# A change to a kernel

A Trainium2 kernel in raw Bass. Each change is traced through the code before it is run; then its result is given, and at the end why.

## The inputs

From the reference program:

~~~python
kernel_name = 'mk_decoder_preln_d2_seqx_r8_1fea44'
~~~

The reference program's inputs, by name, type and shape:

~~~text
x: float32 [4, 256, 256]
ctx_1024: float32 [4, 256, 128]
L0_attn_Wq: float32 [256, 256]
L0_attn_Wk: float32 [64, 256]
L0_attn_Wv: float32 [64, 256]
L0_attn_Wo: float32 [256, 256]
L0_xattn_in_proj_w: float32 [256, 128]
L0_xattn_conv_w: float32 [256, 1, 4]
L0_xattn_conv_b: float32 [256]
L0_xattn_x_proj_w: float32 [40, 256]
L0_xattn_dt_proj_w: float32 [256, 8]
L0_xattn_dt_proj_b: float32 [256]
L0_xattn_A_log: float32 [256, 16]
L0_xattn_D: float32 [256]
L0_ffn_gate_w: float32 [704, 256]
L0_ffn_up_w: float32 [704, 256]
L0_ffn_down_w: float32 [256, 704]
L0_ffn_gate_s: float32 [704]
L0_ffn_up_s: float32 [704]
L0_ffn_down_s: float32 [256]
L1_attn_w_qkv: float32 [3072, 256]
L1_attn_w_o: float32 [256, 2048]
L1_attn_qn_g: float32 [128]
L1_attn_qn_b: float32 [128]
L1_attn_kn_g: float32 [128]
L1_attn_kn_b: float32 [128]
L1_xattn_in_proj_w: float32 [256, 128]
L1_xattn_conv_w: float32 [256, 4]
L1_xattn_conv_b: float32 [256]
L1_xattn_x_proj_w: float32 [40, 256]
L1_xattn_dt_proj_w: float32 [256, 8]
L1_xattn_dt_proj_b: float32 [256]
L1_xattn_A_log: float32 [256, 16]
L1_xattn_D: float32 [256]
L1_ffn_Wr: float32 [32, 256]
L1_ffn_br: float32 [32]
L1_ffn_W1: float32 [32, 128, 256]
L1_ffn_W2: float32 [32, 256, 128]
L1_ffn_Ws1: float32 [256, 256]
L1_ffn_Ws2: float32 [256, 256]
~~~

## The kernel

This version passes the check below. Parts that the changes do not touch are left out, as marked.

~~~python
from contextlib import ExitStack
import concourse.bass as bass
import numpy as np
from concourse import mybir
F32 = mybir.dt.float32
BF16 = mybir.dt.bfloat16
F32R = mybir.dt.float32r
I32 = mybir.dt.int32
ALU = mybir.AluOpType
ACT = mybir.ActivationFunctionType
AX = mybir.AxisListType
P = 128
B, S, HID = 4, 256, 256
T = B * S
NT = T // P
HC = HID // P
DM, DI, DS, DC, DR = 128, 256, 16, 4, 8
DT = DI // P
H0, KV0, D0, WIN0 = 8, 2, 32, 64
REP0 = H0 // KV0
NQK0 = (H0 + KV0) * D0
NQKV0 = NQK0 + KV0 * D0
SCORE0 = 256.0 / (D0 ** 0.5) / 30.0
SOFTCAP = 30.0
W0 = P + WIN0
INTER = 704
NI = (INTER + P - 1) // P
H1, KV1, D1 = 16, 4, 128
REP1 = H1 // KV1
NQ1, NK1 = H1 * D1, KV1 * D1
E, G, KG, K, M, SH = 32, 8, 4, 6, 128, 256
EPG = E // G
ROUTE_SCALE = 2.5
SB_LOADS = 2
WRING = 4
PK_IN = 0
PK_CW = PK_IN + DI
PK_CB = PK_CW + DC * DI
PK_DB = PK_CB + DT
# ... lines 40 to 46 stand in the diff
def mlen(i):
    return min(P, INTER - i * P)
class Chain:
    def __init__(self, eng, sem):
        self.eng, self.sem, self.n = eng, sem, 0
    def step(self, ins):
        self.n += 1
        ins.then_inc(self.sem, 1)
        return self.n
    def wait(self, mark=None):
        self.eng.wait_ge(self.sem, self.n if mark is None else mark)
    def link(self, ins):
        self.step(ins)
        self.wait()
def build(nc, io, out):
    ctx = ExitStack()
    with ctx:
        def sb(name, shape, dt=F32):
            return ctx.enter_context(nc.sbuf_tensor(name, shape, dt))
        def sem(name):
            return ctx.enter_context(nc.semaphore(name))
        X = sb("X", [P, NT, HID])
        H = sb("H", [P, NT, HID])
        hT = sb("hT", [P, HC, T])
        ctxp = sb("ctxp", [P, B, S + DC - 1])
        pkb = sb("pkb", [P, PK_N])
        pk = [pkb, pkb]
        skip = sb("skip", [P, 2, DT])
        dtw = [sb(f"dtw{l}", [DR, DI]) for l in range(2)]
        LW = [pk[l][:, PK_CW:PK_CW + DC * DI].rearrange("p (k n) -> p k n", k=DC) for l in range(2)]
        scan_base = nc.sbuf_base
        DEL = sb("DEL", [P, DT, T])
        DU = sb("DU", [P, DT, T])
        ACC = sb("ACC", [P, DT, T])
        U = ACC
        dA = [sb(f"dA{s}", [P, DT, T]) for s in range(2)]
        hS = [sb(f"hS{s}", [P, DT, T]) for s in range(2)]
        BCb = [sb(f"BCb{s}", [P, 2, T]) for s in range(SB_LOADS)]
        def split(name, place, shape):
            return nc.alloc_sbuf_tensor_at(name, shape, F32R, offset=scan_base + place * DT * T * 4)
        hTh, hTl = split("hTh", 0, [P, HC, T]), split("hTl", 1, [P, HC, T])
        MHh, MHl = split("MHh", 2, [P, 2, T]), split("MHl", 3, [P, 2, T])
        Wh, Wl = split("Wh", 4, [P, WRING, 512]), split("Wl", 5, [P, WRING, 512])
        negA = sb("negA", [P, DT * DS])
        cbh = sb("cbh", [P, DT])
        ident = sb("ident", [P, P])
        identb = sb("identb", [P, P], BF16)
        mask0 = sb("mask0", [P, W0 + P], BF16)
        mask1 = sb("mask1", [P, 3 * P], BF16)
        tabs = sb("tabs", [P, 6, 2, D1])
        lnst = sb("lnst", [P, NT, 6])
        lnmv = sb("lnmv", [P, NT, 2])
        lnve = sb("lnve", [P, NT])
        lnrs = sb("lnrs", [P, NT])
        mhalf = sb("mhalf", [P, NT])
        WA = sb("WA", [P, H1 * HID])
        WGU = WA[:, 0:HC * 2 * INTER].rearrange("p (c n) -> p c n", c=HC)
        WO1 = WA[:, 0:H1 * HID].rearrange("p (h n) -> p h n", h=H1)
        fsc = sb("fsc", [P, 3, NI])
        dsc = sb("dsc", [P, HID])
        WB = sb("WB", [P, HC, NQ1 + 2 * NK1])
        WQKV0 = WB[:, 0, 0:HC * NQKV0].rearrange("p (c n) -> p c n", c=HC)
        WO0 = WB[:, 0, HC * NQKV0:HC * NQKV0 + HC * HID].rearrange("p (c n) -> p c n", c=HC)
        WE = [WB[:, 0, 512 * s:512 * s + 512] for s in range(WRING)]
        WS = [WB[:, 1, 512 * s:512 * s + 512] for s in range(2)]
        WRT = WB[:, 1, 1024:1024 + HC * E].rearrange("p (c e) -> p c e", c=HC)
        BR = WB[0:E, 1, 1024 + HC * E:1024 + HC * E + 1]
        wmean = sb("wmean", [P, HC, H1 + KV1])
        arena = sb("arena", [P, 48 * 256])
        kb = 256
        def ar(k0, n):
            return arena[:, int(k0 * kb):int(k0 * kb) + n]
        Q0 = ar(0, NT * NQKV0).rearrange("p (t n) -> p t n", t=NT)
        RA = ar(12, NT * NQK0).rearrange("p (t n) -> p t n", t=NT)
        RB = ar(22, NT * NQK0).rearrange("p (t n) -> p t n", t=NT)
        SQ0 = ar(12, NT * NQKV0)
# ... lines 123 to 182 left out
        bc_dram = nc.dram_tensor("bc_dram", [2, DS, 2, T], F32, kind="Internal").ap()
# ... lines 184 to 189 left out
        names = """act_chain dve_chain pool_chain init lw_ready conv_mm conv_tanh u_ready xdbl_mm xdbl_copied bc_stored
            dtpre_mm sp_abs sp_exp sp_ln delta_ready du_ready acc_ready da_cols_zero da_ready dbu_ready scan_done c_dve c_pool ssm_acc
            ln_mv ln_rstd ln_h ln_tr_mm ln_tr_act ln_tr_dve qkv0_mm qkv0_copied rope0_cos rope0_sin rope0_add rope0_mean rope0_rot rope0_sq rope0_rs rope0_done v0_ready k4_ready tr0_mm tr0_copied
            s0_mm s0_tanh s0_exp pv0_mm pv0_copied pv0_tr at0_den at0_ready a_tr_mm a_tr_act a_tr_dve o0_mm x_new fsc_ready gate_tanh gate_y gate_mm nega_exp nega_ready pt0_fill
            f_mm f_tanh f_hid fd_mm wdn_ready w1_mean w1_centered tabs_ready job_mm job_sq job_rot job_sum job_rstd job_add job_rope
# ... lines 195 to 208 left out
        def _(sp):
# ... lines 210 to 221 left out
            def load_bc(g):
                sp.wait_ge(s["bc_stored"], 16 * (g // DS + 1))
# ... lines 224 to 227 left out
                src = bc_dram[g // DS, g % DS].rearrange("r t -> (r t)").partition_broadcast(P)
# ... lines 229 to 240 left out
            for g in range(SB_LOADS, DS):
# ... lines 242 to 247 left out
            for g in range(DS, 2 * DS):
                load_bc(g)
            sp.wait_ge(s["job_mm"], len(JOB))
# ... lines 251 to 256 left out
                sp.dma_start(WE[e], io["we"][e]).then_inc(ld_we[e], 16)
            sp.wait_ge(s["gate_stored"], 16)
            for e in range(WRING):
                sp.dma_start(GB[e], gate_dram[e].partition_broadcast(P)).then_inc(ld_gb[e], 16)
            with sp.Fori(1, E // WRING, 1) as i:
                for k in range(WRING):
                    sp.wait_ge(s["m_lo"], WRING * i + (k - WRING + 3))
                    sp.dma_start(WE[k], io["we"][bass.ds(WRING * i + k, 1)].rearrange("a p n -> (a p) n")).then_inc(ld_we[k], 16)
                    sp.dma_start(GB[k], gate_dram[bass.ds(WRING * i + k, 1)].rearrange("a t -> (a t)").partition_broadcast(P)).then_inc(ld_gb[k], 16)
            for hf in range(2):
                sp.wait_ge(s["x_new"], XN_GATE1 + 1 + hf)
                sp.dma_start(outr[:, 4 * hf:4 * hf + 4, :], X[:, 4 * hf:4 * hf + 4, :]).then_inc(s["out_done"], 16)
            sp.wait_ge(s["out_done"], 32)
        @block.gpsimd
        def _(pool):
            gp = nc.gpsimd
            ch = Chain(pool, s["pool_chain"])
            gp.memset(mhalf[:], -0.5).then_inc(s["init"], 1)
            floor = float(np.exp(np.float32(-SOFTCAP)))
            gp.memset(PT0[0][:, :, 0, W0:S], floor).then_inc(s["pt0_fill"], 1)
            gp.memset(PT0[0][:, :, 1, 0:P], floor).then_inc(s["pt0_fill"], 1)
            pool.wait_ge(s["init"], 1)
            def ln_rstd(L):
                for hf in range(2):
                    z = slice(4 * hf, 4 * hf + 4)
                    pool.wait_ge(s["ln_mv"], NT * L + 4 * hf + 4)
                    ch.link(gp.tensor_scalar(lnve[:, z], lnmv[:, z, 1], 1e-5, None, ALU.add))
                    gp.tensor_tensor(lnrs[:, z], lnve[:, z], mhalf[:, z], ALU.pow).then_inc(s["ln_rstd"], 1)
            def zero_cols(l, slot):
                if slot == 0:
                    pool.wait_ge(s["bc_stored"], 16 * (l + 1))
                    pool.wait_ge(s["dtpre_mm"], DT * (l + 1))
                else:
                    pool.wait_ge(s["delta_ready"], l + 1)
                gp.memset(dA[slot][:].rearrange("p d (b s) -> p (d b) s", b=B)[:, :, 0:1], 0.0).then_inc(s["da_cols_zero"], 1)
            def ssm_step(l, n):
                g = DS * l + n
                h = hS[g % 2]
                cb = BCb[g % SB_LOADS][:, 1, :]
                if n in C_ON_DVE[l]:
                    pool.wait_ge(s["c_dve"], c_step(g)[1])
                else:
                    pool.wait_ge(s["scan_done"], g + 1)
                    pool.wait_ge(ld_bc[g % SB_LOADS], 16 * (g // SB_LOADS + 1))
                    gp.tensor_tensor(h[:], h[:], cb.unsqueeze(1).broadcast_to([P, DT, T]), ALU.mult).then_inc(s["c_pool"], 1)
                    pool.wait_ge(s["c_pool"], c_step(g)[1])
                if n == 0:
                    pool.wait_ge(s["acc_ready"], l + 1)
                if g:
                    pool.wait_ge(s["ssm_acc"], g)
                gp.tensor_tensor(ACC[:], ACC[:], h[:], ALU.add).then_inc(s["ssm_acc"], 1)
            ln_rstd(0)
            zero_cols(0, 0)
            pool.wait_ge(s["qkv0_copied"], NT)
            pool.wait_ge(ld["rope0"], 32)
            for hf in range(2):
                for x in range(2):
                    pick = lambda a, y: tb0(a)[:, :, hf, :].rearrange("p b (n d) -> p b n d", d=D0)[:, :, :, 16 * y:16 * y + 16]
                    sn = sin0[:, hf, :].rearrange("p (n d) -> p n d", d=D0)[:, :, 16 * x:16 * x + 16]
                    gp.tensor_tensor(pick(RB, x), pick(QK0, 1 - x), sn.unsqueeze(1).broadcast_to([P, B, H0 + KV0, 16]),
                                     ALU.mult).then_inc(s["rope0_sin"], 1)
                    if hf == 0 and x == 1:
                        zero_cols(0, 1)
            pool.wait_ge(s["rope0_sin"], 4)
            pool.wait_ge(s["rope0_cos"], 1)
            gp.tensor_tensor(QK0, RA, RB, ALU.add).then_inc(s["rope0_add"], 1)
            ssm_step(0, 0)
            pool.wait_ge(s["rope0_mean"], 1)
            gp.tensor_tensor(QKV0, QKV0, heads0(st0[:, 0, :]), ALU.subtract).then_inc(s["rope0_rot"], 1)
            ssm_step(0, 1)
            pool.wait_ge(s["rope0_rs"], 1)
            gp.tensor_tensor(QKV0, QKV0, heads0(st0[:, 2, :]), ALU.mult).then_inc(s["rope0_done"], 1)
            pool.wait_ge(s["rope0_done"], 1)
            gp.memset(PT0[1][:, :, 0, W0:S], floor).then_inc(s["pt0_fill"], 1)
            gp.memset(PT0[1][:, :, 1, 0:P], floor).then_inc(s["pt0_fill"], 1)
# ... lines 332 to 344 stand in the diff
                gp.tensor_tensor(w, w, wmean[:, c, :].unsqueeze(2).broadcast_to([P, H1 + KV1, D1]), ALU.add).then_inc(s["w1_centered"], 1)
            zero_cols(1, 0)
            zero_cols(1, 1)
            step = iter(range(DS))
# ... lines 349 to 355 stand in the diff
                ch.link(gp.tensor_scalar(st[:, 1, :], st[:, 0, :], 1.0 / D1, 1e-5, ALU.mult, ALU.add))
                gp.tensor_tensor(st[:, 2, :], st[:, 1, :], mhalf[:], ALU.pow).then_inc(s["job_rstd"], 1)
                pool.wait_ge(s["job_rot"], 3 * (j + 1))
                gp.tensor_tensor(job_a(j), job_a(j), job_b(j), ALU.add).then_inc(s["job_add"], 1)
            left = DS - SSM1_IN_FFN
# ... lines 361 to 366 stand in the diff
            ln_rstd(5)
            def w_low(x, src):
                slot = x % WRING
                gp.tensor_tensor(Wl[:, slot, :], src, Wh[:, slot, :].bitcast(F32), ALU.subtract).then_inc(s["w_lo"], 1)
            def hid_low(p):
                gp.tensor_tensor(MHl[:, p, :], MH[p], MHh[:, p, :].bitcast(F32), ALU.subtract).then_inc(s["m_lo"], 1)
            for x in range(2):
                pool.wait_ge(s["w_hi"], x + 1)
                w_low(x, WS[x])
            pool.wait_ge(s["h_hi"], 2)
            z = slice(512, 1024)
            gp.tensor_tensor(hTl[:, :, z], hT[:, :, z], hTh[:, :, z].bitcast(F32), ALU.subtract).then_inc(s["h_lo_pool"], 1)
            for x in range(2, 4):
                pool.wait_ge(s["w_hi"], x + 1)
                w_low(x, WE[x - 2])
            for x in range(2):
                pool.wait_ge(s["m_hi"], x + 1)
                hid_low(x)
            with pool.Fori(0, E // WRING - 1, 1) as i:
                for k in range(WRING):
                    pool.wait_ge(s["w_hi"], WRING * i + (k + 5))
                    w_low(k, WE[(k + 2) % WRING])
                    pool.wait_ge(s["m_hi"], WRING * i + (k + 3))
                    hid_low(k % 2)
            for e in range(E - WRING, E):
                if e + 2 < E:
                    pool.wait_ge(s["w_hi"], e + 5)
                    w_low(e, WE[(e + 2) % WRING])
                pool.wait_ge(s["m_hi"], e + 3)
                hid_low(e % 2)
        @block.scalar
        def _(act):
            sc = nc.scalar
            ch = Chain(act, s["act_chain"])
            def conv_tanh(l, d):
                act.wait_ge(s["conv_mm"], DT * l + d + 1)
                act.wait_ge(s["lw_ready"], l + 1)
                c0 = CONV_BANK[l] + 2 * d
                if l:
                    act.wait_ge(s["da_ready"], 2 * DS)
                sc.activation(DEL[:, d, :], ps[:, c0:c0 + 2, :].rearrange("p a b -> p (a b)"), ACT.Tanh,
                              bias=cbh[:, d:d + 1], scale=0.5).then_inc(s["conv_tanh"], 1)
            def xdbl_copy(l):
                act.wait_ge(s["xdbl_mm"], l + 1)
                c0 = CONV_BANK[l]
                sc.copy(dA[0][0:DR + 2 * DS, 0, :], ps[0:DR + 2 * DS, c0:c0 + 2, :].rearrange("p a b -> p (a b)")).then_inc(s["xdbl_copied"], 1)
                act.wait_ge(s["xdbl_copied"], l + 1)
                act.dma_start(bc_dram[l].rearrange("n r t -> (n r) t"), dA[0][DR:DR + 2 * DS, 0, :]).then_inc(s["bc_stored"], 16)
            def softplus(l):
                for d in range(DT):
                    act.wait_ge(s["dtpre_mm"], DT * l + d + 1)
                    c0 = CONV_BANK[l] + 2 * d
                    sc.activation(hS[0][:, d, :], ps[:, c0:c0 + 2, :].rearrange("p a b -> p (a b)"), ACT.Abs,
                                  bias=pk[l][:, PK_DB + d:PK_DB + d + 1]).then_inc(s["sp_abs"], 1)
                act.wait_ge(s["sp_abs"], DT * (l + 1))
                sc.activation(hS[0][:], hS[0][:], ACT.Exp, scale=-1.0).then_inc(s["sp_exp"], 1)
            def softplus_ln(l):
                act.wait_ge(s["sp_exp"], l + 1)
                sc.activation(dA[1][:], hS[0][:], ACT.Ln, bias=1.0).then_inc(s["sp_ln"], 1)
            def neg_a(l):
                act.wait_ge(ld[f"pk{l}"], 48 - 16 * l)
                if l:
                    act.wait_ge(s["da_ready"], 2 * DS)
                sc.activation(negA[:], pk[l][:, PK_A:PK_A + DT * DS], ACT.Exp).then_inc(s["nega_exp"], 1)
                act.wait_ge(s["nega_exp"], l + 1)
                sc.mul(negA[:], negA[:], -1.0).then_inc(s["nega_ready"], 1)
            def ssm_step(l, n):
                g = DS * l + n
                if n == 0:
                    act.wait_ge(s["delta_ready"], l + 1)
                    act.wait_ge(s["nega_ready"], l + 1)
                if n < 2:
                    act.wait_ge(s["da_cols_zero"], 2 * l + n + 1)
                if n >= 2:
                    act.wait_ge(s["scan_done"], g - 1)
                for d in range(DT):
                    o = bands(dA[g % 2][:, d, :])[:, :, 1:S]
                    sc.activation(o, bands(DEL[:, d, :])[:, :, 1:S], ACT.Exp,
                                  scale=negA[:, d * DS + n:d * DS + n + 1]).then_inc(s["da_ready"], 1)
# ... lines 446 to 459 left out
            step = iter(range(DS))
            def steps_to(n):
                for k in step:
                    ssm_step(0, k)
# ... lines 464 to 510 left out
            steps_to(DS - 1)
# ... lines 512 to 522 left out
            step = iter(range(DS))
            for j in range(2 * NI):
# ... lines 525 to 537 left out
                if j in FFN_SSM_AT:
                    ssm_step(1, next(step))
            for n in step:
                if n < SSM1_IN_FFN:
                    ssm_step(1, n)
# ... lines 543 to 549 left out
            def job_copy(b, i, x):
                j = JOB[b, i]
# ... lines 552 to 583 left out
            for kind, a in ATT1_PLAN:
# ... lines 585 to 591 left out
                elif kind == "sq":
                    job_sq(JOB[a])
# ... lines 594 to 601 left out
                elif kind == "da":
                    ssm_step(1, a)
# ... lines 604 to 657 left out
        def _(dve):
            v = nc.vector
            ch = Chain(dve, s["dve_chain"])
            def lw(l):
# ... lines 662 to 664 left out
                ch.step(v.tensor_scalar(cbh[:], pk[l][:, PK_CB:PK_CB + DT], 0.5, None, ALU.mult))
# ... lines 666 to 668 left out
            def u_half(l, d):
                dve.wait_ge(s["conv_tanh"], DT * l + d + 1)
                c0 = CONV_BANK[l] + 2 * d
                return ch.step(v.tensor_scalar(DU[:, d, :], ps[:, c0:c0 + 2, :].rearrange("p a b -> p (a b)"),
# ... lines 673 to 676 left out
            def delta_max(l):
                for d in range(DT):
                    dve.wait_ge(s["sp_abs"], DT * l + d + 1)
                    c0 = CONV_BANK[l] + 2 * d
                    ch.step(v.tensor_scalar(DEL[:, d, :], ps[:, c0:c0 + 2, :].rearrange("p a b -> p (a b)"),
                                            pk[l][:, PK_DB + d:PK_DB + d + 1], 0.0, ALU.add, ALU.max))
            def delta_round(l):
# ... lines 684 to 687 left out
                ch.step(v.tensor_tensor(DEL[:], DEL[:], hS[1][:], ALU.subtract))
# ... lines 689 to 700 left out
            def ssm_dbu(l, n):
                g = DS * l + n
# ... lines 703 to 709 left out
            def ssm_scan(l, n):
                g = DS * l + n
# ... lines 712 to 716 left out
                if n in C_ON_DVE[l]:
                    dve.wait_ge(s["scan_done"], g + 1)
                    v.tensor_tensor(h[:], h[:], bcb[:, 1:2, :].broadcast_to([P, DT, T]), ALU.mult).then_inc(s["c_dve"], 1)
            def ssm_step(l, n):
                ssm_dbu(l, n)
                ssm_scan(l, n)
            def ln_stats(L, hf):
                tiles = range(4 * hf, 4 * hf + 4)
                for t in tiles:
# ... lines 726 to 731 left out
                    ch.step(v.bn_stats(lnst[:, t, :], X[:, t, :]))
# ... lines 733 to 736 left out
            def ln_apply(L, hf):
                dve.wait_ge(s["ln_rstd"], 2 * L + hf + 1)
# ... lines 739 to 772 left out
            ssm_step(0, 1)
# ... lines 774 to 800 left out
            for n in range(2, DS):
                ssm_step(0, n)
                for u in range(B * KV0):
                    if AT0_AT[u] == n:
                        at0(u)
                        if u == A_TR_UNIT:
                            a_tr_copy(0)
            a_tr_copy(1)
            lw(1)
            for hf in both:
                residual(0, "o0_mm", hf + 1, hf)
                ln_stats(1, hf)
            def gate(l):
                dve.wait_ge(s["ssm_acc"], DS * (l + 1))
                for hf in both:
                    ln_apply(1 + 3 * l, hf)
                for hf in both:
                    dve.wait_ge(s["gate_tanh"], 2 * l + hf + 1)
                    flat = H[:, 4 * hf:4 * hf + 4, :].rearrange("p a b -> p (a b)")
                    ch.link(v.scalar_tensor_tensor(flat, hT[:, hf, :], 1.0, flat, ALU.add, ALU.mult))
                    for d in range(DT):
                        gt = H[:, 4 * hf:4 * hf + 4, :].rearrange("p (b h) n -> p b h n", h=2)[:, :, d, :]
                        a = bands(ACC[:, d, :])[:, 2 * hf:2 * hf + 2, :]
                        v.scalar_tensor_tensor(a, a, 0.5, gt, ALU.mult, ALU.mult).then_inc(s["gate_y"], 1)
                for hf in both:
                    residual(0, "gate_mm", 2 * l + hf + 1, hf)
                    ln_stats(2 + 3 * l, hf)
            gate(0)
            marks = [u_half(1, d) for d in range(DT)]
            for hf in both:
                ln_apply(2, hf)
            for hf in both:
                ln_tr_copy(1, hf)
            for d in range(DT):
                u_calc(1, d, marks[d])
            dve.wait_ge(ld["ffn"], 48)
            ch.link(v.tensor_scalar(fsc[:, 2, :], fsc[:, 0, :], 0.5, None, ALU.mult))
            v.tensor_tensor(fsc[:, 1, :], fsc[:, 1, :], fsc[:, 2, :], ALU.mult).then_inc(s["fsc_ready"], 1)
            def w1_means():
                dve.wait_ge(ld["wqkv1"], 16)
                for c in range(HC):
                    ch.step(v.tensor_reduce(wmean[:, c, :], WB[:, c, 0:NQ1 + NK1].rearrange("p (h d) -> p h d", d=D1), AX.X, ALU.add))
                ch.wait()
                v.tensor_scalar(wmean[:], wmean[:], -1.0 / D1, None, ALU.mult).then_inc(s["w1_mean"], 1)
            def tables():
                dve.wait_ge(ld["rope1"], 32)
                for x in range(2):
                    row = lambda i: gains[:, 4 * x + i, :].unsqueeze(1).broadcast_to([P, 2, D1])
                    cs, sn = rope1[:, 2 * x, :, :], rope1[:, 2 * x + 1, :, :]
                    t = lambda i: tabs[:, 3 * x + i, :, :]
                    ch.step(v.tensor_tensor(t(0), cs, row(0), ALU.mult))
                    ch.step(v.tensor_tensor(t(1), sn, row(2), ALU.mult))
                    ch.step(v.tensor_tensor(t(2), cs, row(1), ALU.mult))
                    ch.link(v.tensor_tensor(sn, sn, row(3), ALU.mult))
                    last = v.tensor_tensor(t(2), t(2), sn, ALU.add)
                    ch.step(last)
                ch.wait()
            step = iter(range(DS))
            for j in range(2 * NI):
                m, i, hf = mlen(j // 2), j // 2, j % 2
                dve.wait_ge(s["fsc_ready"], 1)
                dve.wait_ge(s["f_tanh"], j + 1)
                v.scalar_tensor_tensor(ft1[j % 2][0:m, :], fth[j % 2][0:m, :], 1.0, ps[0:m, 2 * (j % 2), :], ALU.add,
                                       ALU.mult).then_inc(s["f_hid"], 1)
                dve.wait_ge(s["f_hid"], 2 * j + 1)
                v.scalar_tensor_tensor(hid0[0:m, i, 512 * hf:512 * hf + 512], ps[0:m, 2 * (j % 2) + 1, :], fsc[0:m, 1, i:i + 1],
                                       ft1[j % 2][0:m, :], ALU.mult, ALU.mult).then_inc(s["f_hid"], 1)
                if j == 1:
                    w1_means()
                if j == PREP_DT:
                    delta_max(1)
                if j == PREP_DT + 1:
                    delta_round(1)
                if j == PREP_DT + 2:
                    delta_sum(1)
# ... lines 876 to 890 stand in the diff
            ln_stats(3, 1)
            ln_apply(3, 1)
            def job(b, i):
                j, x = JOB[b, i], 0 if i else 1
                k = job_bank(j)
                pj = ps[:, k:k + 2, :].rearrange("p t (h d) -> p t h d", d=D1)
                bc = lambda a: a.unsqueeze(2).broadcast_to([P, 2, REP1, a.shape[-1]])
                h4 = lambda a: a.rearrange("p t (h d) -> p t h d", d=D1)
                dve.wait_ge(s["job_sq"], j + 1)
                if j > 1:
                    dve.wait_ge(s["job_rope"], 8 * j)
                hd = D1 // 2
                v.tensor_tensor(h4(job_a(j)), pj, bc(tabs[:, 3 * x, :, :]), ALU.mult).then_inc(s["job_rot"], 1)
                for y in range(2):
                    v.tensor_tensor(h4(job_b(j))[:, :, :, hd * y:hd * y + hd], pj[:, :, :, hd * (1 - y):hd * (1 - y) + hd],
                                    bc(tabs[:, 3 * x + 1, :, hd * y:hd * y + hd]), ALU.mult).then_inc(s["job_rot"], 1)
            def job_sum(b, i):
                j = JOB[b, i]
                if j >= 2:
                    dve.wait_ge(s["job_rope"], 8 * (j - 1))
                dve.wait_ge(s["job_sq"], j + 1)
                v.tensor_reduce(jst[:, j % 2, 0, :], job_s(j).rearrange("p t (h d) -> p (t h) d", d=D1), AX.X, ALU.add).then_inc(s["job_sum"], 1)
            def job_rope(b, i):
                j, x = JOB[b, i], 0 if i else 1
                dve.wait_ge(s["job_add"], j + 1)
                dve.wait_ge(s["job_rstd"], j + 1)
                if j:
                    dve.wait_ge(s["job_tr_mm"], 2 * j)
                for t in range(2):
                    for h in range(REP1):
                        c = slice(D1 * h, D1 * h + D1)
                        v.scalar_tensor_tensor(R[:, t, c], job_a(j)[:, t, c], jst[:, j % 2, 2, REP1 * t + h:REP1 * t + h + 1],
                                               tabs[:, 3 * x + 2, t, :], ALU.mult, ALU.add).then_inc(s["job_rope"], 1)
            def max1(u):
                p = u % 2
                dve.wait_ge(s["s1_mm"], u + 1)
                if u >= 2:
                    dve.wait_ge(s["s1_exp"], 2 * (u - 1))
                ch.step(v.tensor_reduce(nm1[:, p, 0:1], ps[:, 3 + p, 0:P], AX.X, ALU.max, negate=True))
                v.tensor_reduce(nm1[:, p, 1:2], ps[:, 3 + p, P:3 * P], AX.X, ALU.max, negate=True).then_inc(s["s1_max"], 1)
            def norm1(u):
                p = u % 2
                dve.wait_ge(s["s1_exp"], 2 * (u + 1))
                ch.link(v.reciprocal(rc1[:, p, :], sum1[:, p, :]))
                v.tensor_scalar(P1[p][:, 0:P], P1[p][:, 0:P], rc1[:, p, 0:1], None, ALU.mult).then_inc(s["s1_norm"], 1)
                v.tensor_scalar(P1[p][:, P:3 * P], P1[p][:, P:3 * P], rc1[:, p, 1:2], None, ALU.mult).then_inc(s["s1_norm"], 1)
            for kind, a in ATT1_PLAN:
                if kind == "rot":
                    job(*a)
                elif kind == "ln1":
                    ln_tr_copy(2, 1)
                elif kind == "sum":
                    job_sum(*a)
                elif kind == "rope":
                    job_rope(*a)
                elif kind == "max":
                    max1(a)
                elif kind == "norm":
                    norm1(a)
                elif kind == "dbu":
                    ssm_dbu(1, a)
                elif kind == "scan":
                    ssm_scan(1, a)
                elif kind == "res":
                    dve.wait_ge(s["o1_mm"], H1 * (a + 1))
                    x = X[:, 2 * a:2 * a + 2, :].rearrange("p t d -> p (t d)")
                    v.tensor_tensor(x, x, ps[:, 7, :], ALU.add).then_inc(s["x_new"], 1)
            for hf in both:
                ln_stats(4, hf)
            gate(1)
            for hf in both:
                ln_apply(5, hf)
            for hf in both:
                ln_tr_copy(3, hf)
            z = slice(0, 512)
            dve.wait_ge(s["h_hi"], 1)
            v.tensor_tensor(hTl[:, :, z], hT[:, :, z], hTh[:, :, z].bitcast(F32), ALU.subtract).then_inc(s["h_lo_dve"], 1)
            for z in (rGW, rMS, rT8, rE8):
                ch.step(v.memset(z, -1.0))
            dve.wait_ge(s["r_tr"], 1)
            v.tensor_scalar(rS, ps[:, 6, 0:NT * E].rearrange("p (t e) -> p t e", t=NT), 1.0, None, ALU.add).then_inc(s["r_sum"], 1)
            dve.wait_ge(s["r_sum"], 1)
            ch.link(v.reciprocal(rS, rS))
            q4 = rS.rearrange("p t (g e) -> p (t g) e", e=EPG)
            col = lambda i: q4[:, :, i]
            ch.step(v.tensor_tensor(rg[0], col(0), col(1), ALU.max))
            ch.step(v.tensor_tensor(rg[1], col(0), col(1), ALU.min))
            ch.step(v.tensor_tensor(rg[2], col(2), col(3), ALU.max))
            ch.link(v.tensor_tensor(rg[3], col(2), col(3), ALU.min))
            ch.step(v.tensor_tensor(rg[4], rg[0], rg[2], ALU.max))
            ch.step(v.tensor_tensor(rg[5], rg[0], rg[2], ALU.min))
# ... lines 982 to 985 left out
            for t in range(NT):
                ch.step(v.max(rM8[:, t, :], rGW[:, t, 0:G]))
            ch.wait()
            ch.link(v.tensor_copy(rT8[:, :, 0:KG], rM8[:, :, 0:KG]))
            for t in range(NT):
                ch.step(v.match_replace(rGM[:, t, :], rT8[:, t, :], rGW[:, t, :], -2.0))
# ... lines 992 to 996 left out
            for t in range(NT):
                ch.step(v.max(rM8[:, t, :], rMS[:, t, 0:E]))
            ch.wait()
            ch.link(v.tensor_copy(rE8[:, :, 0:K], rM8[:, :, 0:K]))
            for t in range(NT):
                ch.step(v.match_replace(rME[:, t, :], rE8[:, t, :], rMS[:, t, :], -2.0))
# ... lines 1003 to 1023 left out
        def _(pe):
# ... lines 1025 to 1034 left out
            def xdbl(l):
                pe.wait_ge(s["u_ready"], DT * (l + 1))
                xp = pk[l][:, PK_X:PK_N].rearrange("p (d n) -> p d n", d=DT)
                for hf in range(2):
                    for d in range(DT):
                        last = mm(ps[0:DR + 2 * DS, CONV_BANK[l] + hf, :], xp[:, d, :], U[:, d, 512 * hf:512 * hf + 512],
# ... lines 1041 to 1049 left out
            def ln_tr(i, halves=(0, 1)):
                L = TR_LNS[i]
# ... lines 1052 to 1206 left out
            def rope_job(b, i):
                j = JOB[b, i]
                if any(k <= j for k in V_AFTER[1:]):
                    pe.wait_ge(s["v_copied"], sum(k <= j for k in V_AFTER))
                if j == 1:
                    pe.wait_ge(s["x_new"], XN_FFN)
                if j > 1:
                    pe.wait_ge(s["job_rot"], 3 * j)
                    pe.wait_ge(s["job_sq"], j)
                project(b, NQ1 if i == 0 else NK1 * (i - 1), job_bank(j)).then_inc(s["job_mm"], 1)
            def job_tr(b, i, x):
                j = JOB[b, i]
                pe.wait_ge(s["job_rope"], 8 * (j + 1))
# ... lines 1220 to 1227 left out
            def s1(u):
                b, h = u // H1, u % H1
                g, p = h // REP1, u % 2
                pe.wait_ge(s["job_tr_copied"], 2 * max(JOB[b, 0], JOB[b, 1 + g]) + 2)
# ... lines 1232 to 1268 left out
            for kind, a in ATT1_PLAN:
# ... lines 1270 to 1273 left out
                elif kind == "proj":
                    rope_job(*a)
                elif kind == "tr":
                    job_tr(*a)
                elif kind == "s":
                    s1(a)
                elif kind == "pt":
                    pt1(a)
                elif kind == "pv":
                    pv1(a)
                elif kind == "o":
                    o1(a)
            gate_tr(1)
            ln_tr(3)
            pe.wait_ge(ld["route"], 32)
            for hf in range(2):
                ln_ready(3, hf)
                for c in range(HC):
                    last = mm(ps[0:E, 4 + hf, :], WRT[:, c, :], hT[:, c, 512 * hf:512 * hf + 512], start=(c == 0), stop=(c == HC - 1))
            last.then_inc(s["r_mm"], 1)
            def in_parts(out, wh, wl, xh, xl, start, stop, **kw):
                mm(out, wh, xh, start=start, stop=False, **kw)
                mm(out, wh, xl, start=False, stop=False, **kw)
                return mm(out, wl, xh, start=False, stop=stop, **kw)
            def w1(p, slot):
                for hf in range(2):
                    z = slice(512 * hf, 512 * hf + 512)
                    for c in range(HC):
                        m = slice(M * c, M * c + M)
                        last = in_parts(ps[:, 2 * p + hf, :], Wh[:, slot, m], Wl[:, slot, m], hTh[:, c, z], hTl[:, c, z],
                                        start=(c == 0), stop=(c == HC - 1))
                last.then_inc(s["m_mm"], 1)
            def w2(p, slot, first=False, final=False):
                w = slice(HC * M, HC * M + HID)
                for t in range(NT):
                    z = slice(P * t, P * t + P)
                    last = in_parts(ps[:, 4 + t // 2, 256 * (t % 2):256 * (t % 2) + 256], MHh[:, p, z], MHl[:, p, z],
                                    Wh[:, slot, w], Wl[:, slot, w], start=(first and t % 2 == 0), stop=final, skip_group_check=True)
                last.then_inc(s["m_out"], 1)
            pe.wait_ge(s["h_lo_dve"], 1)
            pe.wait_ge(s["h_lo_pool"], 1)
            pe.wait_ge(s["w_lo"], 1)
            w1(0, 0)
            pe.wait_ge(s["r_exp"], 1)
            for t in range(NT):
                last = tr(ps[:, 6, E * t:E * t + E], rET[:, P * t:P * t + P], ident[0:E, 0:E])
            last.then_inc(s["r_tr"], 1)
            pe.wait_ge(s["w_lo"], 2)
            w1(1, 1)
            pe.wait_ge(s["m_lo"], 1)
            pe.wait_ge(s["r_sum"], 1)
            w2(0, 0, first=True)
            pe.wait_ge(s["w_lo"], 3)
            w1(0, 2)
            pe.wait_ge(s["m_lo"], 2)
            w2(1, 1)
            pe.wait_ge(s["r_gate"], 1)
            for t in range(NT):
                last = tr(ps[0:E, 2 + t // 4, P * (t % 4):P * (t % 4) + P], rGate[:, t, :], ident[:])
            last.then_inc(s["gt_mm"], 1)
            pe.wait_ge(s["gt_copied"], 1)
            pe.wait_ge(s["w_lo"], 4)
            w1(1, 3)
            with pe.Fori(0, E // WRING - 1, 1) as i:
                for k in range(WRING):
                    pe.wait_ge(s["w_lo"], WRING * i + (k + 5))
                    pe.wait_ge(s["m_gated"], WRING * i + (k + 1))
                    w1(k % 2, k)
                    pe.wait_ge(s["m_lo"], WRING * i + (k + 3))
                    w2(k % 2, (k + 2) % WRING)
            for e in range(E - WRING, E):
                if e + 2 < E:
                    pe.wait_ge(s["w_lo"], e + 5)
                    pe.wait_ge(s["m_gated"], e + 1)
                    w1(e % 2, e % WRING)
                pe.wait_ge(s["m_lo"], e + 3)
# ... lines 1350 to 1357 stand in the diff
    parts = {}
    def at(slot, *p):
        parts.setdefault(slot, []).append(p)
    def rope_job(slot, b, i):
        at(slot, "proj", (b, i))
        at(slot, "sq", (b, i))
        at(slot + 1, "rot", (b, i))
        at(slot + 1, "sum", (b, i))
        at(slot + 3, "rope", (b, i))
        for x in range(2):
            at(slot + 4, "tr", (b, i, x))
            at(slot + 4, "trc", (b, i, x))
    def v_job(slot, b):
        at(slot, "v", b)
# ... lines 1372 to 1384 stand in the diff
            v_job(H1 * b + 2 * REP1, b + 1)
    cost = {"rot": 2.4, "sum": 1.2, "rope": 1.7, "dbu": 2.2, "scan": 2.2}
    ssm = []
    for n in range(SSM1_IN_FFN, DS):
        ssm += [("da", n), ("dbu", n), ("scan", n)]
    price = lambda p: cost.get(p[0], 0) * (2 if p[0] == "scan" and p[1] in C_ON_DVE[1] else 1)
    total = sum(price(p) for u in range(units) for p in parts.get(u, [])) + sum(price(p) for p in ssm)
    plan = []
    spent = 0.0
    ok = lambda q: 0 <= q < units
    for u in range(min(parts), units + 4):
        mine = parts.get(u, [])
        pick = lambda *kinds: [p for kind in kinds for p in mine if p[0] == kind]
        tr, trc = pick("tr"), pick("trc")
        if ok(u - 4) and (u - 4) % H1 == H1 - 1:
            plan.append(("res", (u - 4) // H1))
        if ok(u + 1) or u == -1:
            plan.append(("s", u + 1))
        plan += tr[:1] + trc[:1]
        if ok(u):
            plan += [("max", u), ("exp", u)]
        if ok(u - 1):
            plan.append(("norm", u - 1))
        if ok(u - 2):
            plan += [("pv", u - 2), ("at", u - 2)]
        if ok(u - 3):
            plan.append(("o", u - 3))
        plan += tr[1:] + trc[1:]
        plan += pick("ln1", "v", "vc", "proj")
        if ok(u - 1):
            plan += [("pt", u - 1), ("ptc", u - 1)]
        plan += pick("sq", "wo1", "rope", "rot", "sum")
        if ok(u):
            spent += sum(price(p) for p in mine)
            while ssm and spent + price(ssm[0]) / 2 < total * (u + 1) / (0.9 * units):
                spent += price(ssm[0])
                plan.append(ssm.pop(0))
    return plan + ssm
ATT1_PLAN = att1_plan()
JOB = {a: j for j, a in enumerate(a for kind, a in ATT1_PLAN if kind == "proj")}
V_AFTER = [sum(kind == "proj" for kind, a in ATT1_PLAN[:ATT1_PLAN.index(("v", b))]) for b in range(B)]
_ORDER = ["x", "ctxp", "pk0", "pk1", "dtw0", "dtw1", "ident", "identb", "mask0", "mask1", "cos0", "sin0", "rope1", "gains",
          "wqkv0", "wo0", "ffn", "wdn", "skip", "fsc", "dsc", "wqkv1", "wo1", "we", "wrt", "br"]
def _layout(i):
    bf16 = mybir.dt.np(BF16)
    f = np.float32
    a = {k: np.asarray(v) for k, v in i.items()}
    o = {"x": a["x"]}
    c = np.zeros((P, B, S + DC - 1), f)
    c[:, :, DC - 1:] = a["ctx_1024"].transpose(2, 0, 1)
    o["ctxp"] = c
    chan = lambda z: z.reshape(DT, P, -1).transpose(1, 0, 2).reshape(P, -1)
    rows = lambda z: np.broadcast_to(z.reshape(1, -1), (P, z.size))
    for l in range(2):
        q = lambda n: a[f"L{l}_xattn_{n}"]
        cw = q("conv_w").reshape(DI, DC)
        xp = q("x_proj_w")
        order = list(range(DR)) + [DR + DS * r + n for n in range(DS) for r in range(2)]
        o[f"pk{l}"] = np.concatenate([q("in_proj_w").T, rows(cw.T), chan(q("conv_b")), chan(q("dt_proj_b")),
                                      chan(q("A_log")), chan(xp[order].T)], 1)
        o[f"dtw{l}"] = q("dt_proj_w").T
    wt = lambda w: w.T.reshape(-1, P, w.shape[0]).transpose(1, 0, 2)
    o["wqkv0"] = wt(np.concatenate([a["L0_attn_Wq"], a["L0_attn_Wk"], a["L0_attn_Wv"]], 0))
    o["wo0"] = wt(a["L0_attn_Wo"])
    gu = wt(np.concatenate([a["L0_ffn_gate_w"], a["L0_ffn_up_w"]], 0)).reshape(P, -1)
    dn = np.zeros((NI * P, HID), f)
    dn[:INTER] = a["L0_ffn_down_w"].T
    o["ffn"], o["wdn"] = gu, dn.reshape(NI, P, HID).transpose(1, 0, 2)
    o["skip"] = np.stack([chan(a[f"L{l}_xattn_D"]) for l in range(2)], 1)
    sc = np.zeros((2, NI * P), f)
    sc[0, :INTER], sc[1, :INTER] = a["L0_ffn_gate_s"], a["L0_ffn_up_s"]
    o["fsc"] = sc.reshape(2, NI, P).transpose(2, 0, 1)
    o["dsc"] = rows(a["L0_ffn_down_s"])
    o["wqkv1"] = wt(a["L1_attn_w_qkv"])
    o["wo1"] = wt(a["L1_attn_w_o"])
# ... lines 1460 to 1497 left out
~~~

## The check

Each version is built for the chip and then run in the instruction-level simulator with its race detector on. The run must end, and the outputs must be finite and agree with the reference within bounds. A version can fail by a data race, a semaphore race, a deadlock, NaN or inf, wrong values, a read of memory that it has not written, or a refusal by the build. The simulator fills memory that was never written with NaN and refuses most reads of bytes that still belong to an earlier tile.

## Change 1, to the kernel above

~~~diff
--- before.py
+++ after.py
@@ -40,7 +40,7 @@
 PK_A = PK_DB + DT
 PK_X = PK_A + DT * DS
 PK_N = PK_X + DT * (DR + 2 * DS)
-C_ON_DVE = {0: [n for n in range(DS) if n not in (4, 8, 12)], 1: [n for n in range(DS) if n % 3 == 1]}
+C_ON_DVE = {0: [n for n in range(DS) if n not in (3, 7, 11)], 1: [n for n in range(DS) if n % 3 == 1]}
 def c_step(g):
     mine = lambda q: q % DS in C_ON_DVE[q // DS]
     return ("c_dve" if mine(g) else "c_pool"), sum(mine(q) == mine(g) for q in range(g + 1))
@@ -332,13 +332,13 @@
             gp.memset(V0[:, :, D0:D0 + 1], 1.0).then_inc(s["pt0_fill"], 1)
             for n in range(2, DS):
                 ssm_step(0, n)
+            ln_rstd(1)
+            ln_rstd(2)
             pool.wait_ge(ld["wdn"], 16)
             pool.wait_ge(ld["ffn"], 48)
             for i in range(NI):
                 m = mlen(i)
                 gp.tensor_tensor(WDN[0:m, i, :], WDN[0:m, i, :], dsc[0:m, :], ALU.mult).then_inc(s["wdn_ready"], 1)
-            ln_rstd(1)
-            ln_rstd(2)
             pool.wait_ge(s["w1_mean"], 1)
             for c in range(HC):
                 w = WB[:, c, 0:NQ1 + NK1].rearrange("p (h d) -> p h d", d=D1)
@@ -349,7 +349,6 @@
             for _ in range(SSM1_IN_FFN - 1):
                 ssm_step(1, next(step))
             ln_rstd(3)
-            ssm_step(1, next(step))
             def job(j):
                 pool.wait_ge(s["job_sum"], j + 1)
                 st = jst[:, j % 2]
@@ -361,6 +360,8 @@
             for kind, a in ATT1_PLAN:
                 if kind == "sum":
                     job(JOB[a])
+                    if JOB[a] == 1:
+                        ssm_step(1, SSM1_IN_FFN - 1)
                 if kind == "scan":
                     ssm_step(1, a)
             ln_rstd(4)
@@ -876,15 +877,13 @@
                 if j == PREP_DT + 3:
                     delta_u(1)
                     d_u(1)
-                if j == 10:
-                    tables()
                 if j in FFN_SSM_AT:
                     ssm_step(1, next(step))
-            for n in step:
-                if n < SSM1_IN_FFN:
-                    ssm_step(1, n)
+            ssm_step(1, 0)
+            tables()
             residual(4, "fd_mm", 2, 0)
             ln_stats(3, 0)
+            ssm_step(1, 1)
             ln_apply(3, 0)
             ln_tr_copy(2, 0)
             residual(4, "fd_mm", 4, 1)
@@ -1350,8 +1349,8 @@
                 w2(e % 2, (e + 2) % WRING, final=(e == E - 1))
 AT0_AT = [7, 8, 10, 11, 12, 14, 15, 15]
 A_TR_UNIT = 4
-SSM1_IN_FFN = 3
-FFN_SSM_AT = [10]
+SSM1_IN_FFN = 2
+FFN_SSM_AT = []
 PREP_XDBL, PREP_DT = 1, 3
 def att1_plan():
     units = B * H1
@@ -1372,13 +1371,14 @@
         at(slot, "vc", b)
     rope_job(-8, 0, 0)
     rope_job(-7, 0, 1)
+    rope_job(-6, 0, 2)
     at(-7, "wo1", 0)
     at(-6, "ln1", 0)
     v_job(-5, 0)
     for b in range(B):
         for g in range(KV1):
             u = H1 * b + REP1 * g
-            if b or g:
+            if b or g > 1:
                 rope_job(u - 6, b, g + 1)
         if b + 1 < B:
             rope_job(H1 * b + REP1, b + 1, 0)
~~~

### Trace

1. The diff, in order.
 - `C_ON_DVE[0]`: pool's own C steps in layer 0 move from n = 4, 8, 12 to 3, 7, 11. Touches `c_dve`/`c_pool` counts, `hS`, `BCb`.
 - Pool: `ln_rstd(1)`, `ln_rstd(2)` move ahead of the WDN scaling. Touches `ln_mv`, `ln_rstd`, `wdn_ready`.
 - Pool: `ssm_step(1, next(step))` after `ln_rstd(3)` is removed; `ssm_step(1, SSM1_IN_FFN - 1)` follows `job(1)`. Touches `ssm_acc`, `ACC`.
 - DVE: `tables()` and two ssm steps move behind the FFN loop, around `residual(4, "fd_mm", 2, 0)` and `ln_stats(3, 0)`.
 - `SSM1_IN_FFN` 3 to 2, `FFN_SSM_AT` emptied.
 - `att1_plan`: job (0,2) moves from slot -2 to slot -6; the loop condition becomes `if b or g > 1`. Touches `job_mm`, `job_sq`, `job_rot`, `job_rope`, `job_sum` and the job banks and buffers.

2. C split. At g = 3 pool waits `scan_done` 4 and `ld_bc[1]` 16*(3//2+1) = 32, multiplies `hS[1]`, then waits `c_step(3)` = ("c_pool", 1). DVE skips its C for n = 3. For g = 4 DVE does C, and `c_step(4)` gives c_dve count 4 (n = 0, 1, 2, 4). At g = 11 the pool count is 3; layer 1's n = 0 gives c_pool 4. Every printed count comes from the same list. The slot guards of `ssm_dbu` and `load_bc` are left out, so nothing is concluded about them.

3. `ln_rstd` earlier. Does anything it waits for need `wdn_ready`? `ln_rstd(1)` waits `ln_mv` 12 and 16, from DVE's `ln_stats(1, hf)` after the layer 0 steps. `ln_rstd(2)` waits 20 and 24, from `gate(0)`, which needs `ssm_acc` 16, `ln_rstd`, `gate_tanh` and `gate_mm`. Pool has issued all sixteen adds beforehand. The printed chain never touches `wdn_ready`, so this move only delays the scaling.

4. Layer 1 steps on pool. `range(SSM1_IN_FFN - 1)` now gives one trip, n = 0: wait `scan_done` 17, C, `acc_ready` 2, `ssm_acc` 16, add. Then `ln_rstd(3)` waits `ln_mv` 28 and 32. DVE runs `ssm_step(1, 0)`, `tables()`, the residual and `ln_stats(3, 0)`, which supplies 28; `ssm_step(1, 1)` sits between and does its own C (1 % 3 == 1). ACT, with `FFN_SSM_AT` empty, issues n = 0 and 1 after its FFN loop, waiting `da_cols_zero` 3 and 4; pool's `zero_cols(1, 0)` and `zero_cols(1, 1)` precede. Pool adds n = 1 after `job(1)`; plan scans start at n = 2 and only where `ok(u)`, u >= 0. Each step is consumed once on each engine.

5. `tables()` later. It is still ahead of the first plan "rot" on DVE, which reads `tabs`; its closing `ch.wait()` comes before. Whether another tile reuses the `rope1` bytes meanwhile is decided by lines left out.

6. Jobs in the new plan. `rope_job(slot, ...)` puts proj and sq at slot, rot and sum at slot+1, rope at slot+3, tr at slot+4. The first three:
 - (0,0), slot -8: proj -8, rot/sum -7, rope -5, tr -4.
 - (0,1), slot -7: proj -7, rot/sum -6, rope -4, tr -3.
 - (0,2), slot -6: proj -6, rot/sum -5, rope -3, tr -2.
 `JOB` numbers by proj order: 0, 1, 2. Later proj slots begin 2, 4, 6, 10, 14, 18, 20, so the numbering of later jobs is unchanged. `V_AFTER[0]` becomes 3 and `V_AFTER[1]` stays 6 (slots -8, -7, -6, 2, 4, 6 before slot 8).

7. PE side for j = 2. `rope_job` waits `job_rot` 3*2 = 6 and `job_sq` 2. DVE's rot of job 0 (u = -7) and job 1 (u = -6) supply 3 each, and neither needs proj 2. The rot of j = 1 has no `job_rope` wait, since the guard is `if j > 1`. The projection proceeds.

8. DVE side for j = 2. Within one u the plan appends `pick("sq", "wo1", "rope", "rot", "sum")`, so DVE's stream is:
 - u = -7: rot 0, sum 0
 - u = -6: ln1, rot 1, sum 1
 - u = -5: rope 0, rot 2, sum 2
 - u = -4: rope 1
 - u = -3: rope 2
 Does rot 2 find what it waits for? `job` has `if j > 1: dve.wait_ge(s["job_rope"], 8 * j)`, i.e. 16. `job_rope` is raised once per `scalar_tensor_tensor(R...)`, in `for t in range(2)` times `for h in range(REP1)` = 2*4 = 8 per job. Only rope 0 stands before rot 2, giving 8. Rope 1, the source of 9 to 16, stands at u = -4, behind the wait on the same in-order DVE stream.

9. Could something else raise `job_rope`? The printed increment is DVE's own. PE's `job_tr` waits `8 * (j + 1)`, so 8 belongs to job 0 and 16 to job 1; `job_sum` uses `8 * (j - 1)` on the same scale. All of them read the counter as exactly eight per job.

10. Check against the former placement: (0,2) at slot -2 put rot 2 at u = -1, after rope 1 at u = -4, so 16 was reached. Steady slots 2 apart also work: job at 2 ropes at u = 5, job at 4 rotates at u = 5, and rope is picked before rot. A spacing of one slot fails as soon as j > 1. Jobs 0 and 1, also one apart, escape through `if j > 1`.

11. Consequences. DVE stops at rot 2. Pool completes `job(1)` and `ssm_step(1, 1)`, then stops at `job(2)` on `job_sum` 3. PE stops at the transpose of job 1, needing `job_rope` 16. SP never sees `job_mm` reach `len(JOB)`. No engine can release DVE.

12. Weighing. The self-wait on `job_rope` is fixed by program order and holds on every schedule. A race through moved `tables()`, the new C split or the hidden job banks is possible only through omitted lines, and no printed line shows one. The forecast is a deadlock in the layer 1 attention prologue, at DVE's rotation of job 2.

Verdict before the run: it deadlocks (chance of passing: 3 in 100).

### Result

The version deadlocked.

~~~text
DeadlockException: Deadlock detected!
simulate(): machine quiescent with 24 timeline(s) still parked — deadlock:
  core 0 I-1016: parked on SemWait { wait: SyncWait { sync_type: semaphore, id: 206, ant_name: Some("job_tr_mm"), wait_mode: sem_ge_imm, wait_value: Some(3), wait_reg: None }, receive_overhead_ns: 8 }
  core 0 I-162: parked on SemWait { wait: SyncWait { sync_type: semaphore, id: 146, ant_name: Some("dbu_ready"), wait_mode: sem_ge_imm, wait_value: Some(19), wait_reg: None }, receive_overhead_ns: 0 }
[cut]
~~~

## Trying a fix

Step 8 found it: rot 2 needs `job_rope` 16 before rope 1 on the same DVE stream. The message, cut, shows `job_tr_mm` parked at 3, job 1's first transpose, and `dbu_ready` at 19, layer 1 step n = 2, which DVE issues only in the stopped plan.

~~~diff
--- before.py
+++ after.py
@@ -1372,5 +1372,5 @@
     rope_job(-8, 0, 0)
     rope_job(-7, 0, 1)
-    rope_job(-6, 0, 2)
+    rope_job(-5, 0, 2)
     at(-7, "wo1", 0)
     at(-6, "ln1", 0)
~~~

At slot -5 the rotation of job 2 falls at u = -4, where `pick` puts rope 1 first, so `job_rope` reaches 16. Rope 2 at -2 follows both transposes of job 1. `V_AFTER[0]` returns to 2, because v precedes proj within u = -5, and later numbers stay. The guard, likely for a reused buffer, is kept. Left-out bank guards, the new C split and the moved `tables()` could still hide a second fault, but no printed line shows one. Chance of passing: 77 in 100.

The patched version passed the check.

The run confirms that with job (0,2) at slot -5 the plan completes without deadlock or race in the simulator; the patched version was not run on a chip. The guard `8 * j` stays, and the move to slot -5 cures the fault. It gives up one slot of the advance: -5 instead of -6, still three ahead of -2. Calling the guard one for a reused buffer is a guess at left-out lines. The reading of `dbu_ready` 19 as step n = 2 assumes one increment per step, which is left out too. The uncut part of the message does not show DVE's own wait; that comes from the printed plan and code. The printed loop's jobs stand at least two slots apart and need no mending.

## Why change 1 failed

An engine with an in-order queue must not wait on a count that only its own later instructions raise. The rule comes from `dve.wait_ge(s["job_rope"], 8 * j)`, which from j = 2 asks that the rope of job j - 1 be issued before the rotation of job j. The former slot -2 met it, since the rotation at -1 came after rope 1 at -4.

A chip would hang too: VectorE's queue is strict FIFO, as the Trainium skill's PSUM page states.

The trace in hindsight. The forecast was right. Step 8 decided it; steps 9 and 10 excluded another source and explained why the former slot escaped. Step 11's claim that PE stops at the transpose of job 1 agrees with the message. One detail of step 1 is wrong: with `FFN_SSM_AT = [10]` only DVE's n = 0 ran inside the FFN loop, so only that step and `tables()` move behind it. Steps n = 1 and 2 already ran after the loop; n = 1 now moves past `ln_stats(3, 0)`, and n = 2 goes to the plan. The forecast does not rest on this. Steps 2 and 5 left the `hS`/`BCb` guards and the `rope1` bytes open on left-out lines. The patched version keeps the `C_ON_DVE` split and the moved `tables()` and passes, which closes both doubts for the simulator only.

To carry over. When a job is moved earlier in a software-pipelined plan, list the in-order stream of each engine around it and check that every wait on a counter that only that engine raises is met by increments issued before the wait, above all where jobs end up one slot apart.
